# A change to a kernel

A Trainium2 kernel in raw Bass. Each change is traced through the code before it is run; then its result is given, and at the end why.

## The inputs

The reference program's inputs, by name, type and shape:

~~~text
L0_attn_x: float32 [1, 2048, 128]
L0_attn_Wq: float32 [128, 1024]
L0_attn_Wk: float32 [128, 1024]
L0_attn_Wv: float32 [128, 1024]
L0_attn_Wo: float32 [1024, 128]
L0_attn_W_feat: float32 [64, 128]
L0_ffn_Wr1: float32 [128, 32]
L0_ffn_br1: float32 [32]
L0_ffn_Wr2: float32 [32, 8]
L0_ffn_br2: float32 [8]
L0_ffn_Ws1: float32 [128, 512]
L0_ffn_bs1: float32 [512]
L0_ffn_Ws2: float32 [512, 128]
L0_ffn_bs2: float32 [128]
L0_ffn_We1: float32 [8, 128, 512]
L0_ffn_be1: float32 [8, 512]
L0_ffn_We2: float32 [8, 512, 128]
L0_ffn_be2: float32 [8, 128]
~~~

## The kernel

This version passes the check below. Parts that the changes do not touch are left out, as marked.

~~~python
from contextlib import ExitStack
import concourse.bass as bass
import concourse.mybir as mybir
F32 = mybir.dt.float32
F32R = mybir.dt.float32r
U32 = mybir.dt.uint32
I32 = mybir.dt.int32
ALU = mybir.AluOpType
ACT = mybir.ActivationFunctionType
AX = mybir.AxisListType
P = 128
HD = 64
NF = 128
HG = 4
NCHUNK = 16
UNIT = 4
TU = UNIT * P
EV = HD + 1
LN_EPS = 1e-5
EPS = 1e-6
def build(nc, x, Wq, Wk, Wv, Wo, W_feat, Wr1, br1, Wr2, br2, Ws1, bs1, Ws2, bs2, We1, be1, We2, be2, out):
    T, C = x.shape[1], x.shape[2]
    H = Wq.shape[1] // HD
    NG = H // HG
    GW = HG * HD
    NU = NCHUNK // UNIT
    R = Wr1.shape[1]
    E, _, I = We1.shape
    IB = I // P
    TOP = 2
    TILES = TOP * NCHUNK + E - 1
    SHIFT = P.bit_length() - 1
    RING = 3
# ... lines 34 to 36 left out
    x_slots = nc.dram_tensor("x_slots", (TILES * P, C), F32, kind="Internal").ap()
    y_slots = nc.dram_tensor("y_slots", (TILES * P, C), F32, kind="Internal").ap()
    with ExitStack() as ctx:
        def sb(name, shape, dt=F32):
            return ctx.enter_context(nc.sbuf_tensor(name, shape, dt))
        def sem(name):
            return ctx.enter_context(nc.semaphore(name))
# ... lines 44 to 49 left out
        mean_var = sb("mean_var", [P, NCHUNK, 2])
        rstd = sb("rstd", [P, NCHUNK])
        minus_half = sb("minus_half", [P, NCHUNK])
        minus_mean = sb("minus_mean", [P, NCHUNK])
        w_raw = sb("w_raw", [P, 3, GW])
        w_hi = sb("w_hi", [P, 3, GW], F32R)
# ... lines 56 to 66 left out
        places, used = {}, 0
        for name, size in (("probs", HG * P), ("k_tok", HG * NF), ("state", 2 * HG * EV), ("y", HG * HD), ("yT", 2 * P)):
            places[name] = slice(used, used + size)
            used += size
        small = sb("small", [P, used])
# ... lines 72 to 97 left out
        before = sb("before", [P, P])
# ... lines 99 to 116 left out
        EARLY = E + 1 - 4 * TU // I
        stack_hi = e1_hi[:, EARLY:, :].rearrange("p e i -> p (e i)").rearrange("p (s h t) -> p s h t", s=2, h=2)
        stack_lo = e1_lo[:, EARLY:, :].rearrange("p e i -> p (e i)").rearrange("p (s h t) -> p s h t", s=2, h=2)
        s1_rows = sb("s1_rows", [P, P])
        s1_b = sb("s1_b", [P, IB])
        e1_b = sb("e1_b", [P, E, I])
        squares = e1_b[:, 0:2, :]
        e2 = sb("e2", [P, E + 1, IB, C])
        acc = xn
        x_ring = sb("x_ring", [P, RING, C])
        y_ring = sb("y_ring", [P, RING, C])
        got = e1_raw[:, :, :].rearrange("p a (b k c) -> p (a b) k c", b=2, k=TOP)
        bank = [ctx.enter_context(nc.psum_tensor(f"bank{i}", [P, 512], F32)) for i in range(8)]
        PROJ, VY, FEAT, SCORE, KTOK, OUT, STATE = bank[0], bank[1], bank[2:4], bank[4], bank[5], bank[6], bank[7]
        x_in = [sem(f"x_in{i}") for i in range(NU)]
        w_in = [sem("wq_in"), sem("wk_in"), sem("wv_in")]
        wo_in, wf_in = sem("wo_in"), sem("wf_in")
        r_in, b_in, e2_in, bd_in, e1b_in = sem("r_in"), sem("b_in"), sem("e2_in"), sem("bd_in"), sem("e1b_in")
        e1_in = [sem("e1_in0"), sem("e1_in1")]
        out_done = sem("out_done")
        consts_done = sem("consts_done")
        bd_zero = sem("bd_zero")
        half_done = sem("half_done")
        var_done, eps_done, pow_done, rstd_done = sem("var_done"), sem("eps_done"), sem("pow_done"), sem("rstd_done")
        r_split = sem("r_split")
        w_hi_done = [sem("wq_hi_done"), sem("wk_hi_done"), sem("wv_hi_done")]
        w_split = [sem("wq_split"), sem("wk_split"), sem("wv_split")]
        hi_done = sem("hi_done")
        e1_split, late_split = sem("e1_split"), sem("late_split")
        xn_done, xn_half_done = sem("xn_done"), sem("xn_half_done")
        xt_ready, xhi_done, xlo_done = sem("xt_ready"), sem("xhi_done"), sem("xlo_done")
        dve = sem("dve")
        rh_ready, rh_done, lg_ready = sem("rh_ready"), sem("rh_done"), sem("lg_ready")
        lg_done, ex_done, d_done, e2x_done = sem("lg_done"), sem("ex_done"), sem("d_done"), sem("e2x_done")
        w_done, wt_ready, wt_done = sem("w_done"), sem("wt_ready"), sem("wt_done")
        wf_high, wf_split = sem("wf_high"), sem("wf_split")
        proj_ready = sem("proj_ready")
        q_high, q_low, squared, sq_high = sem("q_high"), sem("q_low"), sem("squared"), sem("sq_high")
        sq_low = [sem("sq0_low"), sem("sq1_low")]
        feat_ready, phi_done = sem("feat_ready"), sem("phi_done")
        score_ready, masked = sem("score_ready"), sem("masked")
        ktok_ready, ktok_done = sem("ktok_ready"), sem("ktok_done")
        outp_ready, y_done = sem("outp_ready"), sem("y_done")
        vy_ready, v_done, yt_ready, yt_done = sem("vy_ready"), sem("v_done"), sem("yt_ready"), sem("yt_done")
        den_done, lgs_done = sem("den_done"), sem("lgs_done")
        st_ready, st_done, s_added = sem("st_ready"), sem("st_done"), sem("s_added")
        chosen_done, rank_ready, rank_done, slots_done = sem("chosen_done"), sem("rank_ready"), sem("rank_done"), sem("slots_done")
        experts_done, zeroed = sem("experts_done"), sem("zeroed")
        scattered = [sem(f"scattered{u}") for u in range(NU)]
        tile_in = [sem(f"tile_in{i}") for i in range(RING)]
        h_ready, h_done = sem("h_ready"), sem("h_done")
        o_ready, o_done = sem("o_ready"), sem("o_done")
        t_ready, t_hi, t_lo = sem("t_ready"), sem("t_hi"), sem("t_lo")
        l1_ready, l1_biased, l1_done = sem("l1_ready"), sem("l1_biased"), sem("l1_done")
        ht_ready, ht_done = sem("ht_ready"), sem("ht_done")
        l2_ready, l2_done = sem("l2_ready"), sem("l2_done")
# ... lines 173 to 177 left out
        FEAT_AHEAD, PROJ_AHEAD = 4, 5
        KEPT = NCHUNK + FEAT_AHEAD
        def group_0(step, after, between):
            for i in range(-PROJ_AHEAD, NCHUNK):
                step(0, i, (0, KEPT))
                between(i)
            after(0)
        def slot_kept(step):
            step(1, -1, (KEPT, NG * NCHUNK))
        def other_groups(eng, step, after, between, first_chunk):
            slots = (KEPT, NG * NCHUNK)
            first_chunk()
            with eng.Fori(1, NG - 1) as g:
                for i in range(NCHUNK):
                    step(g, i, slots)
                after(g)
            for i in range(NCHUNK):
                step(NG - 1, i, slots)
                between(i)
            after(NG - 1)
        def proj_bank(i):
            return SCORE if i < 0 and (i + PROJ_AHEAD) % 2 else PROJ
        def ahead(g, i, by, slots):
            return not isinstance(g, int) or slots[0] <= g * NCHUNK + i + by < slots[1]
        HEADS = ((slice(0, HD), 0), (slice(HD, P), 1))
        def nothing(i):
            pass
        L1_AHEAD, X_AHEAD, LOAD_AHEAD = 2, RING, 2 * RING
        assert TILES > 2 * LOAD_AHEAD
        def over_tiles(eng, turn, shared_end, attention_start):
            for s in range(-LOAD_AHEAD, RING):
                turn(s, s % RING, s // RING)
                if s == -L1_AHEAD:
                    shared_end()
            with eng.Fori(1, (TILES - LOAD_AHEAD) // RING) as r:
                for k in range(RING):
                    turn(r * RING + k, k, r)
            for s in range(TILES - LOAD_AHEAD, TILES):
                turn(s, s % RING, s // RING)
                if s == TILES - 1 - L1_AHEAD:
                    attention_start()
        def within(s, by):
            return not isinstance(s, int) or 0 <= s + by < TILES
        RESPLIT = {9: (0, 14), 11: (1, 16), 12: (2, 16)}
        GATHERS = {i: (i // 3 * 4 + 2, i // 3 * 4 + 3) if i % 3 == 2 else (i // 3 * 4 + i % 3,) for i in range(NCHUNK // 4 * 3)}
        GATES = {12: (0,), 13: (1,), 14: (2, 3)}
        POOL_PARTS = tuple((u * UNIT, (u + 1) * UNIT) for u in range(NU - 1))
        DVE_PARTS = ((NCHUNK - UNIT, NCHUNK - 1), (NCHUNK - 1, NCHUNK))
        ROUTER = {-5: (0, 1), -4: (2, 3)}
        LOGITS = {-3: (0, 1), -2: (2,), -1: (3,)}
        RANK_STEP = 5
        WEIGHTS_STEP = NCHUNK - 2
        ZERO_DMAS = -(-TILES // NCHUNK)
        @block.sync
        def _(sp):
            for u in range(NU):
                sp.dma_start(x_sb[:, u * UNIT:(u + 1) * UNIT, :], x_d[:, u * UNIT:(u + 1) * UNIT, :]).then_inc(x_in[u], 16)
            for j, (src, arrived) in enumerate(((Wq, w_in[0]), (Wk, w_in[1]), (Wv, w_in[2]))):
                sp.dma_start(w_raw[:, j, :], src[:, 0:GW]).then_inc(arrived, 16)
            sp.wait_ge(bd_zero, 1)
            sp.dma_start(wr1[:, 0:R], Wr1).then_inc(r_in, 16)
            sp.dma_start(br1_c[:, :], br1.rearrange("(r a) -> r a", a=1)).then_inc(r_in, 16)
            sp.dma_start(wr2[0:R, :], Wr2).then_inc(r_in, 16)
            sp.dma_start(wr2[R:R + 1, :], br2.rearrange("(a e) -> a e", a=1)).then_inc(r_in, 16)
            sp.dma_start(wf_raw[0:HD, 0, :], W_feat).then_inc(wf_in, 16)
            sp.dma_start(wf_raw[HD:P, 1, :], W_feat).then_inc(wf_in, 16)
            sp.dma_start(wo[:, :, :], Wo.rearrange("(b p) c -> p b c", p=P)).then_inc(wo_in, 16)
            for j, src in enumerate((Wq, Wk, Wv)):
                sp.wait_ge(w_split[j], 1)
                sp.dma_start(w_raw[:, j, :], src[:, GW:2 * GW]).then_inc(w_in[j], 16)
            def first_layer(e):
                if e >= EARLY + 2:
                    sp.wait_ge(late_split, e - 1 - EARLY)
                elif e >= 2:
                    sp.wait_ge(e1_split, e - 1)
                sp.dma_start(e1_raw[:, e % 2, :], Ws1 if e == 0 else We1[e - 1]).then_inc(e1_in[e % 2], 16)
            first_layer(0)
            first_layer(1)
# ... lines 256 to 279 left out
            def turn(s, k, r):
                if within(s, LOAD_AHEAD):
                    if not isinstance(s, int) or s >= -X_AHEAD:
                        sp.wait_ge(t_ready, s + (X_AHEAD + 1))
                    sp.dma_start(x_ring[:, k, :], x_by_tile[:, bass.ds(s + LOAD_AHEAD, 1), :]).then_inc(tile_in[k], 16)
                if within(s, 0):
                    sp.wait_ge(l2_done, s + 1)
                    sp.dma_start(y_by_tile[:, bass.ds(s, 1), :], y_ring[:, k, :]).then_inc(stored[k], 16)
            over_tiles(sp, turn, lambda: None, lambda: None)
            with sp.Fori(1, NG - 1) as g:
                for j, src in enumerate((Wq, Wk, Wv)):
                    sp.wait_ge(w_split[j], g + 1)
                    sp.dma_start(w_raw[:, j, :], src[:, bass.ds((g + 1) * GW, GW)]).then_inc(w_in[j], 16)
            for parts, complete in ((POOL_PARTS, pool_res_done), (DVE_PARTS, res_done)):
                for j, (first, upto) in enumerate(parts):
                    sp.wait_ge(complete, j + 1)
                    sp.dma_start(out_d[:, first:upto, :], x_sb[:, first:upto, :]).then_inc(out_done, 16)
            sp.wait_ge(out_done, 16 * (len(POOL_PARTS) + len(DVE_PARTS)))
        @block.gpsimd
        def _(pool):
            nc.gpsimd.memset(ident[:, :], 0.0).then_inc(consts_done, 1)
            pool.wait_ge(consts_done, 1)
            nc.gpsimd.affine_select(out=ident[:, :], in_=ident[:, :], compare_op=ALU.not_equal, fill=1.0, base=0,
                                    pattern=[[-1, P]], channel_multiplier=1).then_inc(consts_done, 1)
            nc.gpsimd.memset(minus_half[:, :], -0.5)
            nc.gpsimd.memset(s1_rows[:, :], 0.0)
            nc.gpsimd.memset(wr1[:, :], 0.0).then_inc(bd_zero, 1)
            nc.gpsimd.memset(ones[:, :], 1.0)
            nc.gpsimd.memset(before[:, :], 1.0)
            nc.gpsimd.iota(iota_t[:, :, :], pattern=[[1, TILES], [0, E - 1]], base=0, channel_multiplier=0,
                           allow_small_or_imprecise_dtypes=True)
            nc.gpsimd.iota(iota_e[:, :, :], pattern=[[0, NCHUNK], [1, E]], base=0, channel_multiplier=0,
                           allow_small_or_imprecise_dtypes=True)
            nc.gpsimd.memset(causal[:, :], 1.0).then_inc(consts_done, 1)
            pool.wait_ge(consts_done, 3)
            nc.gpsimd.affine_select(out=causal[:, :], in_=causal[:, :], compare_op=ALU.is_ge, fill=0.0, base=0,
                                    pattern=[[1, P]], channel_multiplier=-1)
            for u in range(NU):
                part = slice(u * UNIT, (u + 1) * UNIT)
                pool.wait_ge(var_done, u + 1)
                nc.gpsimd.tensor_scalar(rstd[:, part], mean_var[:, part, 1], LN_EPS, None, ALU.add).then_inc(eps_done, 1)
                pool.wait_ge(eps_done, u + 1)
                nc.gpsimd.tensor_tensor(rstd[:, part], rstd[:, part], minus_half[:, part], ALU.pow).then_inc(pow_done, 1)
            nc.gpsimd.affine_select(out=before[:, :], in_=before[:, :], compare_op=ALU.is_gt, fill=0.0, base=0,
                                    pattern=[[1, P]], channel_multiplier=-1).then_inc(consts_done, 1)
            splits = [0]
            def split(hi, lo, raw):
                nc.gpsimd.tensor_copy(hi, raw).then_inc(hi_done, 1)
                splits[0] += 1
                pool.wait_ge(hi_done, splits[0])
                return nc.gpsimd.tensor_tensor(lo, raw, hi.bitcast(F32), ALU.subtract)
            pool.wait_ge(r_in, 64)
            split(wr1_hi, wr1_lo, wr1[:, :]).then_inc(r_split, 1)
            nc.gpsimd.memset(v1[:, :, :, :, HD:EV], 1.0).then_inc(consts_done, 1)
            pool.wait_ge(r_split, 1)
            pool.wait_ge(consts_done, 5)
            def step(g, i, slots):
                if ahead(g, i, PROJ_AHEAD, slots):
                    s = (i + PROJ_AHEAD) % 2
                    slot_end = g * NCHUNK + (i + PROJ_AHEAD + 1)
                    def low(rows, h):
                        return nc.gpsimd.tensor_tensor(stack_lo[rows, s, h, :], squares[rows, s, :],
                                                       stack_hi[rows, s, h, :].bitcast(F32), ALU.subtract)
                    if not isinstance(slot_end, int) or slot_end > 1:
                        pool.wait_ge(sq_low[0], slot_end - 1)
                        pool.wait_ge(sq_low[1], slot_end - 1)
                    pool.wait_ge(sq_high, slot_end * 2 - 1)
                    low(slice(HD, P), 0).then_inc(sq_low[0], 1)
                    if i >= 0:
                        pool.wait_ge(sq_low[0], slot_end)
                        pool.wait_ge(sq_high, slot_end * 2)
                        low(slice(0, HD), 1).then_inc(sq_low[1], 1)
            def scatter(k, n):
                nc.gpsimd.indirect_dma_start(x_slots, bass.IndirectOffsetOnAxis(ap=slot[:, k, n:n + 1], axis=0),
                                             xn[:, n, :], None).then_inc(scattered[n // UNIT], 16)
            SCATTER_STEP = RANK_STEP + 3
            def first_layer(e):
                pool.wait_ge(e1_in[e % 2], 16 * (e // 2 + 1))
                split(e1_hi[:, e, :], e1_lo[:, e, :], e1_raw[:, e % 2, :]).then_inc(e1_split, 1)
            def between(i):
                if -1 <= i < EARLY + 1:
                    pool.wait_ge(sq_low[0], i + PROJ_AHEAD + 1)
                    pool.wait_ge(sq_low[1], i + PROJ_AHEAD + 1)
                if i == -1:
                    nc.gpsimd.memset(s_sum[:, :, :], 0.0).then_inc(consts_done, 1)
                    pool.wait_ge(consts_done, 6)
                if i == 0:
                    nc.gpsimd.memset(be2_bd[:, :, :], 0.0).then_inc(bd_zero, 1)
                    pool.wait_ge(bd_zero, 2)
                if 1 <= i < EARLY + 1:
                    first_layer(i - 1)
                    pool.wait_ge(e1_split, i)
                if i >= SCATTER_STEP:
                    if i == SCATTER_STEP:
                        pool.wait_ge(slots_done, 1)
                        pool.wait_ge(zeroed, 16 * ZERO_DMAS)
                    n = i - SCATTER_STEP
                    for m in range(n, NCHUNK if i == NCHUNK - 1 else n + 1):
                        for k in range(TOP):
                            scatter(k, m)
                    if i + 1 + PROJ_AHEAD < KEPT:
                        pool.wait_ge(scattered[n // UNIT], 16 * TOP * (n % UNIT + 1))
            def after(g):
                pass
            group_0(step, after, between)
            def gather_chunks(i):
                for n in GATHERS.get(i, ()):
                    if n == 0:
                        for k in range(RING):
                            pool.wait_ge(stored[k], 16 * (TILES // RING))
                    if n >= 4:
                        pool.wait_ge(combined, n - 3)
                    for k in range(TOP):
                        nc.gpsimd.indirect_dma_start(got[:, n % 4, k, :], None, y_slots,
                                                     bass.IndirectOffsetOnAxis(ap=slot[:, k, n:n + 1], axis=0)).then_inc(gathered[n % 4], 16)
                for n in GATHERS.get(i, ()):
                    pool.wait_ge(gathered[n % 4], 16 * TOP * (n // 4 + 1))
            slot_kept(step)
            other_groups(pool, step, after, gather_chunks, lambda: None)
            for j, (first, upto) in enumerate(POOL_PARTS):
                part = slice(first, upto)
                pool.wait_ge(g_done, j + 1)
                pool.wait_ge(s_added, (NG - 1) * NCHUNK + upto)
                nc.gpsimd.tensor_tensor(s_sum[:, part, :], s_sum[:, part, :], acc[:, part, :], ALU.mult).then_inc(pool_m_done, 1)
                pool.wait_ge(pool_m_done, j + 1)
                nc.gpsimd.tensor_tensor(x_sb[:, part, :], x_sb[:, part, :], s_sum[:, part, :], ALU.add).then_inc(pool_res_done, 1)
        @block.tensor
        def _(pe):
            def mm3(dst, l_hi, l_lo, r_hi, r_lo, start=True, stop=True):
                nc.tensor.matmul(dst, l_hi, r_hi, start=start, stop=False)
                nc.tensor.matmul(dst, l_hi, r_lo, start=False, stop=False)
                return nc.tensor.matmul(dst, l_lo, r_hi, start=False, stop=stop)
# ... lines 412 to 419 left out
            def step(g, i, slots):
# ... lines 421 to 437 left out
                def feature(h):
                    j = n + FEAT_AHEAD
                    s = (i + FEAT_AHEAD) % 2
                    if h == 0:
                        pe.wait_ge(q_low, j + 1)
                    pe.wait_ge(sq_low[h], j + 1)
                    if not isinstance(j, int) or j > 0:
                        pe.wait_ge(phi_done, j * 2 + (h - 1))
                    mm3(FEAT[h][:, :], wf_hi[:, h, :], wf_lo[:, h, :], stack_hi[:, s, h, :],
                        stack_lo[:, s, h, :]).then_inc(feat_ready, 1)
                def project():
                    b = (i + PROJ_AHEAD) % UNIT
                    t0 = (i + PROJ_AHEAD) % NCHUNK // UNIT * TU
                    if b == 0 and t0 == 0:
                        pe.wait_ge(w_split[0], g + (i + PROJ_AHEAD) // NCHUNK + 1)
                    if b == 2 and t0 == 0:
                        pe.wait_ge(w_split[1], g + (i + PROJ_AHEAD) // NCHUNK + 1)
                    if i >= 2 - PROJ_AHEAD:
                        left = n + (PROJ_AHEAD if i >= 0 else PROJ_AHEAD - 1)
                        pe.wait_ge(q_low, left)
                    cols = slice(b % 2 * P, b % 2 * P + P)
                    mm3(proj_bank(i)[:, :], w_hi[:, b // 2, cols], w_lo[:, b // 2, cols], xT_hi[:, t0:t0 + TU],
                        xT_lo[:, t0:t0 + TU]).then_inc(proj_ready, 1)
                def values():
                    j = (i + FEAT_AHEAD) % NCHUNK
                    if j == 0:
                        pe.wait_ge(w_split[2], g + (i + FEAT_AHEAD) // NCHUNK + 1)
                    if i > -FEAT_AHEAD:
                        pe.wait_ge(v_done, n + FEAT_AHEAD)
                    last = mm3(VY[:, 0:GW], xT_hi[:, j * P:(j + 1) * P], xT_lo[:, j * P:(j + 1) * P],
                               w_hi[:, 2, :], w_lo[:, 2, :])
                    last.then_inc(vy_ready, 1)
# ... lines 470 to 515 left out
            def output(g, i, dst):
                pe.wait_ge(yt_done, g * NCHUNK + (i + 1))
                for p in range(2):
                    last = nc.tensor.matmul(dst[:, 384:384 + C], yT[:, p, :], wo[:, bass.ds(g * 2 + p, 1), :],
                                            start=(p == 0), stop=(p == 1))
                last.then_inc(st_ready, 1)
            def after(g):
                if not isinstance(g, int) or g > 0:
                    output(g, NCHUNK - 1, OUT)
# ... lines 525 to 555 left out
            def shared_first(u):
                for b in range(IB):
                    if u == 0 and b == 1:
                        output(0, NCHUNK - 1, OUT)
                    if u > 0:
                        pe.wait_ge(h_done, (u - 1) * IB + b + 1)
                    cols = slice(b * P, (b + 1) * P)
                    t = slice(u * TU, (u + 1) * TU)
                    mm3(bank[b][:, :], e1_hi[:, 0, cols], e1_lo[:, 0, cols], xT_hi[:, t], xT_lo[:, t]).then_inc(h_ready, 1)
            def shared_second(u):
                pe.wait_ge(h_done, (u + 1) * IB)
                if u >= 2:
                    pe.wait_ge(o_done, u - 1)
                dst = bank[4 + u % 2]
                nc.tensor.matmul(dst[:, :], wtokT[:, :], be2_bd[:, u * UNIT:(u + 1) * UNIT, :], start=True,
                                 stop=False, skip_group_check=True)
                for c in range(UNIT):
                    for b in range(IB):
                        last = nc.tensor.matmul(dst[:, c * P:(c + 1) * P], hid[:, u % 2, b, c * P:(c + 1) * P],
                                                e2[:, E, b, :], start=False, stop=(b == IB - 1), skip_group_check=True)
                last.then_inc(o_ready, 1)
# ... lines 577 to 593 left out
            def expert_of(k):
                return pe.snap(experts[k], min_val=0, max_val=E - 1)
            def turn(s, k, r):
                if within(s, 0):
                    if isinstance(s, int) and s == 0:
                        pe.wait_ge(o_done, NU)
                    pe.wait_ge(l1_done, s + 1)
# ... lines 601 to 603 left out
                if within(s, X_AHEAD):
                    if not isinstance(s, int) or s > -X_AHEAD:
                        pe.wait_ge(t_lo, s + X_AHEAD)
                    pe.wait_ge(tile_in[k], (r + X_AHEAD // RING + 1) * 16)
# ... lines 608 to 629 left out
        def _(act):
            def normalise(u):
                act.wait_ge(rstd_done, u + 1)
                for n in range(u * UNIT + UNIT // 2, (u + 1) * UNIT):
                    last = nc.scalar.activation(xn[:, n, :], x_sb[:, n, :], ACT.Identity, bias=minus_mean[:, n:n + 1],
                                                scale=rstd[:, n:n + 1])
                last.then_inc(xn_half_done, 1)
            def high_part(u):
                act.wait_ge(xt_ready, u + 1)
                nc.scalar.copy(xT_hi[:, u * TU:(u + 1) * TU], bank[u][:, :]).then_inc(xhi_done, 1)
            normalise(0)
            normalise(1)
            high_part(0)
            normalise(2)
            act.wait_ge(w_in[0], 16)
            nc.scalar.copy(w_hi[:, 0, :], w_raw[:, 0, :]).then_inc(w_hi_done[0], 1)
            high_part(1)
            normalise(3)
            high_part(2)
            high_part(3)
            for j in range(1, 3):
                act.wait_ge(w_in[j], 16)
                nc.scalar.copy(w_hi[:, j, :], w_raw[:, j, :]).then_inc(w_hi_done[j], 1)
            act.wait_ge(r_in, 64)
            router_bank = [bank[5], bank[6], bank[7], bank[5]]
            def step(g, i, slots):
                n = g * NCHUNK + i
                if i in RESPLIT and (not isinstance(g, int) or g == 0):
                    j, readers = RESPLIT[i]
                    act.wait_ge(w_in[j], g * 16 + 32)
                    act.wait_ge(vy_ready if j == 2 else proj_ready, g * NCHUNK + readers)
                    nc.scalar.copy(w_hi[:, j, :], w_raw[:, j, :]).then_inc(w_hi_done[j], 1)
                if 0 <= i < NCHUNK - 1:
                    act.wait_ge(ktok_ready, g * (NCHUNK - 1) + (i + 1))
                    nc.scalar.copy(k_tok[:, :, :], KTOK[:, :]).then_inc(ktok_done, 1)
                def features(h):
                    b, u = i % UNIT, (i + FEAT_AHEAD) // UNIT % 2
                    act.wait_ge(feat_ready, n * 2 + (2 * FEAT_AHEAD + h + 1))
                    nc.scalar.activation(phi[:, u, b // 2, b % 2 * 2 + h, :], FEAT[h][:, :], ACT.Exp).then_inc(phi_done, 1)
                def values():
                    act.wait_ge(vy_ready, n + FEAT_AHEAD + 1)
                    if i >= 0:
                        act.wait_ge(yt_ready, n + 1)
                    if i == -FEAT_AHEAD:
                        act.wait_ge(consts_done, 5)
                    nc.scalar.copy(v1[:, (i + FEAT_AHEAD) // UNIT % 2, i % UNIT, :, 0:HD],
                                   VY[:, 0:GW].rearrange("p (h d) -> p h d", d=HD)).then_inc(v_done, 1)
                if ahead(g, i, PROJ_AHEAD, slots):
                    s = (i + PROJ_AHEAD) % 2
                    act.wait_ge(proj_ready, n + PROJ_AHEAD + 1)
                    nc.scalar.activation(squares[HD:P, s, :], proj_bank(i)[0:HD, :], ACT.Square)
                    nc.scalar.activation(squares[0:HD, s, :], proj_bank(i)[HD:P, :], ACT.Square).then_inc(squared, 1)
                    act.wait_ge(squared, n + PROJ_AHEAD + 1)
                    nc.scalar.copy(stack_hi[HD:P, s, 0, :], squares[HD:P, s, :]).then_inc(sq_high, 1)
                    nc.scalar.copy(stack_hi[0:HD, s, 1, :], squares[0:HD, s, :]).then_inc(sq_high, 1)
                    if i >= 0:
                        for rows, h in HEADS:
                            last = nc.scalar.copy(stack_hi[rows, s, h, :], proj_bank(i)[rows, :])
                        last.then_inc(q_high, 1)
                if i < 0 and ahead(g, i, FEAT_AHEAD, slots):
                    values()
                if ahead(g, i, FEAT_AHEAD, slots):
                    features(0)
                    features(1)
                    if i >= 0:
                        values()
                if i >= 0:
                    act.wait_ge(yt_ready, n + 1)
                    nc.scalar.copy(yT[:, :, :], VY[:, GW:2 * GW]).then_inc(yt_done, 1)
            def after(g):
                pass
            def between(i):
                for u in ROUTER.get(i, ()):
                    act.wait_ge(rh_ready, u + 1)
                    nc.scalar.activation(hr[0:R, u * TU:(u + 1) * TU], router_bank[u][0:R, :], ACT.Relu,
                                         bias=br1_c[:, :]).then_inc(rh_done, 1)
                if i == WEIGHTS_STEP:
                    act.wait_ge(wt_ready, 1)
                    nc.scalar.copy(wtokT[:, :], KTOK[:, 0:P])
                    nc.scalar.copy(s1_b[:, :], KTOK[:, P:P + IB]).then_inc(wt_done, 1)
                if i == 1:
                    act.wait_ge(lgs_done, 1)
                    nc.scalar.activation(gate[:, :, :], gate[:, :, :], ACT.Exp).then_inc(ex_done, 1)
                if i == 3:
                    act.wait_ge(d_done, 1)
                    nc.scalar.activation(row2[:, :], row2[:, :], ACT.Exp, scale=0.5).then_inc(e2x_done, 1)
            group_0(step, after, between)
            act.wait_ge(wt_done, 1)
            for u in range(NU):
                for b in range(IB):
                    act.wait_ge(h_ready, u * IB + b + 1)
                    nc.scalar.activation(hid[:, u % 2, b, :], bank[b][:, :], ACT.Silu,
                                         bias=s1_b[:, b:b + 1]).then_inc(h_done, 1)
            def turn(s, k, r):
                if within(s, 0):
                    act.wait_ge(ht_ready, s + 1)
                    for half in range(2):
                        b = slice(half * IB // 2, (half + 1) * IB // 2)
                        nc.scalar.copy(hT_tile[:, b, :], bank[4][:, b.start * P:b.stop * P]).then_inc(ht_done, 1)
                if within(s, X_AHEAD):
                    act.wait_ge(t_ready, s + (X_AHEAD + 1))
                    nc.scalar.copy(xg_hi[:, k, :], bank[3][:, 0:P]).then_inc(t_hi, 1)
                if within(s, L1_AHEAD):
                    kk = (k + L1_AHEAD) % RING
                    act.wait_ge(l1_biased, s + (L1_AHEAD + 1))
                    nc.scalar.activation(h_tile[:, kk, :], h_tile[:, kk, :], ACT.Silu).then_inc(l1_done, 1)
            over_tiles(act, turn, lambda: None, lambda: None)
            slot_kept(step)
            def gate_steps(i):
                for u in GATES.get(i, ()):
                    act.wait_ge(combined, (u + 1) * UNIT)
                    part = slice(u * UNIT, (u + 1) * UNIT)
                    nc.scalar.activation(acc[:, part, :], acc[:, part, :], ACT.Silu).then_inc(g_done, 1)
            other_groups(act, step, after, gate_steps, lambda: None)
        @block.vector
        def _(vec):
            chain = [0]
            def link(ins):
                chain[0] += 1
                ins.then_inc(dve, 1)
                vec.wait_ge(dve, chain[0])
            nc.vector.memset(wf_raw[HD:P, 0, :], -0.5)
            nc.vector.memset(wf_raw[0:HD, 1, :], -0.5)
            nc.vector.memset(hr[R:R + 1, :], 1.0).then_inc(half_done, 1)
            def moments(u):
                vec.wait_ge(x_in[u], 16)
                for n in range(u * UNIT, (u + 1) * UNIT):
                    last = nc.vector.bn_stats(stats[:, n, :], x_sb[:, n, :])
                link(last)
                for n in range(u * UNIT, (u + 1) * UNIT):
                    last = nc.vector.bn_aggr(mean_var[:, n, :], stats[:, n, :])
                last.then_inc(var_done, 1)
            def scale(u):
                part = slice(u * UNIT, (u + 1) * UNIT)
                vec.wait_ge(pow_done, u + 1)
                nc.vector.scalar_tensor_tensor(minus_mean[:, part], mean_var[:, part, 0], -1.0, rstd[:, part],
                                               ALU.mult, ALU.mult).then_inc(rstd_done, 1)
                for n in range(u * UNIT, u * UNIT + UNIT // 2):
                    last = nc.vector.tensor_scalar(xn[:, n, :], x_sb[:, n, :], mean_var[:, n, 0:1], rstd[:, n:n + 1],
                                                   ALU.subtract, ALU.mult)
                last.then_inc(xn_done, 1)
            def low_part(u):
                vec.wait_ge(xhi_done, u + 1)
                t = slice(u * TU, (u + 1) * TU)
                nc.vector.tensor_tensor(xT_lo[:, t], bank[u][:, :], xT_hi[:, t].bitcast(F32),
                                        ALU.subtract).then_inc(xlo_done, 1)
            moments(0)
            moments(1)
            scale(0)
            moments(2)
# ... lines 780 to 783 left out
            scale(3)
            vec.wait_ge(w_hi_done[0], 1)
            nc.vector.tensor_tensor(w_lo[:, 0, :], w_raw[:, 0, :], w_hi[:, 0, :].bitcast(F32),
                                    ALU.subtract).then_inc(w_split[0], 1)
            for u in range(1, NU):
# ... lines 789 to 794 left out
            for j in range(1, 3):
                vec.wait_ge(w_hi_done[j], 1)
                nc.vector.tensor_tensor(w_lo[:, j, :], w_raw[:, j, :], w_hi[:, j, :].bitcast(F32),
                                        ALU.subtract).then_inc(w_split[j], 1)
            def step(g, i, slots):
                n = g * NCHUNK + i
                if i in RESPLIT and (not isinstance(g, int) or g == 0):
                    j = RESPLIT[i][0]
                    vec.wait_ge(w_hi_done[j], g + 2)
                    nc.vector.tensor_tensor(w_lo[:, j, :], w_raw[:, j, :], w_hi[:, j, :].bitcast(F32),
                                            ALU.subtract).then_inc(w_split[j], 1)
                if i >= 0:
                    vec.wait_ge(score_ready, n + 1)
                    nc.vector.tensor_tensor(probs[:, :, :], SCORE[:, :].rearrange("p (h q) -> p h q", q=P),
                                            causal[:, :].unsqueeze(1).to_broadcast([P, HG, P]), ALU.mult).then_inc(masked, 1)
                def stack_q():
                    s = (i + PROJ_AHEAD) % 2
                    if i < 0:
                        vec.wait_ge(squared, n + PROJ_AHEAD + 1)
                        for rows, h in HEADS:
                            last = nc.vector.tensor_copy(stack_hi[rows, s, h, :], proj_bank(i)[rows, :])
                        last.then_inc(q_high, 1)
                    vec.wait_ge(q_high, n + PROJ_AHEAD + 1)
                    for rows, h in HEADS:
                        last = nc.vector.tensor_tensor(stack_lo[rows, s, h, :], proj_bank(i)[rows, :],
                                                       stack_hi[rows, s, h, :].bitcast(F32), ALU.subtract)
                    last.then_inc(q_low, 1)
                if i < 0 and ahead(g, i, PROJ_AHEAD, slots):
                    stack_q()
                    s = (i + PROJ_AHEAD) % 2
                    vec.wait_ge(sq_high, (n + PROJ_AHEAD + 1) * 2)
                    nc.vector.tensor_tensor(stack_lo[0:HD, s, 1, :], squares[0:HD, s, :],
                                            stack_hi[0:HD, s, 1, :].bitcast(F32), ALU.subtract).then_inc(sq_low[1], 1)
                if i >= 0:
                    vec.wait_ge(outp_ready, n + 1)
                    o = OUT[:, 0:HG * EV].rearrange("p (h e) -> p h e", e=EV)
                    nc.vector.tensor_scalar(den[:, :], o[:, :, HD], NF * EPS, None, ALU.add).then_inc(den_done, 1)
                    vec.wait_ge(den_done, n * 2 + 1)
                    nc.vector.reciprocal(den[:, :], den[:, :]).then_inc(den_done, 1)
                    vec.wait_ge(den_done, n * 2 + 2)
                    nc.vector.tensor_tensor(y[:, :, :], o[:, :, 0:HD], den[:, :].unsqueeze(2).to_broadcast([P, HG, HD]),
                                            ALU.mult).then_inc(y_done, 1)
                    if ahead(g, i, PROJ_AHEAD, slots):
                        stack_q()
                    vec.wait_ge(st_ready, g * (NCHUNK + 1) + (i + 1))
                    if i > 0:
                        gather(i - 1, STATE)
                    if i < NCHUNK - 1:
                        new, old = state[:, (i + 1) % 2, :, :], state[:, i % 2, :, :]
                        delta = STATE[:, 0:HG * EV].rearrange("p (h e) -> p h e", e=EV)
                        if i == 0:
                            nc.vector.tensor_copy(new, delta).then_inc(st_done, 1)
                        else:
                            vec.wait_ge(st_done, g * (NCHUNK - 1) + i)
                            nc.vector.tensor_tensor(new, delta, old, ALU.add).then_inc(st_done, 1)
            def gather(i, src):
                nc.vector.tensor_tensor(s_sum[:, i, :], src[:, 384:384 + C], s_sum[:, i, :], ALU.add).then_inc(s_added, 1)
            def after(g):
                vec.wait_ge(st_ready, g * (NCHUNK + 1) + (NCHUNK + 1))
                gather(NCHUNK - 1, OUT)
            def bc(a, k=E):
                return a.unsqueeze(2).to_broadcast([P, NCHUNK, k])
            def between(i):
# ... lines 858 to 862 left out
                if i == 0:
                    vec.wait_ge(lg_done, 1)
                    link(nc.vector.tensor_reduce(row1[:, :], gate[:, :, :], AX.X, ALU.max))
                    nc.vector.tensor_tensor(gate[:, :, :], gate[:, :, :], bc(row1[:, :]), ALU.subtract).then_inc(lgs_done, 1)
                if i == 2:
                    vec.wait_ge(ex_done, 1)
                    link(nc.vector.tensor_reduce(row1[:, :], gate[:, :, :], AX.X, ALU.add))
                    link(nc.vector.reciprocal(row1[:, :], row1[:, :]))
                    link(nc.vector.tensor_tensor(gate[:, :, :], gate[:, :, :], bc(row1[:, :]), ALU.mult))
                    for n in range(NCHUNK):
                        last = nc.vector.max(top[:, n, :], gate[:, n, :])
                    link(last)
                    nc.vector.tensor_tensor(row2[:, :], top[:, :, 1], top[:, :, 0], ALU.subtract).then_inc(d_done, 1)
                if i == 3:
                    for n in range(NCHUNK):
                        last = nc.vector.max_index(top_at[:, n, :], top[:, n, :], gate[:, n, :])
                    link(last)
                    link(nc.vector.tensor_copy(top_e[:, :, :], top_at[:, :, 0:2]))
                if i == 4:
                    vec.wait_ge(e2x_done, 1)
                    link(nc.vector.tensor_scalar(row1[:, :], row2[:, :], 1.0, None, ALU.add))
                    link(nc.vector.reciprocal(tp[:, 0, :], row1[:, :]))
                    nc.vector.tensor_tensor(tp[:, 1, :], tp[:, 0, :], row2[:, :], ALU.mult)
                    for k in range(TOP):
                        last = nc.vector.tensor_tensor(chosen[:, k, :, :], iota_e[:, :, :], bc(top_e[:, :, k]), ALU.is_equal)
                    link(last)
                    nc.vector.tensor_tensor(wtmp[:, :, :], chosen[:, 0, :, :], chosen[:, 1, :, :], ALU.add).then_inc(chosen_done, 1)
                if i == RANK_STEP:
                    vec.wait_ge(rank_ready, 1)
                    nc.vector.tensor_copy(ranks[:, :, :, :], KTOK[:, 0:2 * P]).then_inc(rank_done, 1)
                    vec.wait_ge(rank_done, 1)
                    for e in range(E):
                        last = nc.vector.tensor_tensor_scan(upto[:, :, e], ones[:, 0:NCHUNK], ranks[:, 1, :, e], 0.0,
                                                            ALU.mult, ALU.add)
                    link(last)
                    link(nc.vector.tensor_scalar(count_i[:, :], upto[:, NCHUNK - 1, :], float(P - 1), None, ALU.add))
                    link(nc.vector.tensor_scalar(count_i[:, :], count_i[:, :], SHIFT, None, ALU.arith_shift_right))
# ... lines 900 to 913 left out
                if i == RANK_STEP + 3:
# ... lines 915 to 920 left out
                    link(last)
                    nc.vector.tensor_tensor(wtok[:, :, :], chosen[:, 0, :, :], chosen[:, 1, :, :], ALU.add).then_inc(w_done, 1)
            vec.wait_ge(consts_done, 5)
            group_0(step, after, between)
# ... lines 925 to 931 left out
            def expert_sum(u):
                vec.wait_ge(scattered[u], 16 * TOP * UNIT)
                vec.wait_ge(o_ready, u + 1)
                nc.vector.tensor_tensor(acc[:, u * UNIT:(u + 1) * UNIT, :],
                                        bank[4 + u % 2][:, :].rearrange("p (n c) -> p n c", c=C),
                                        bs2_b[:, :].unsqueeze(1).to_broadcast([P, UNIT, C]), ALU.add).then_inc(o_done, 1)
            for u in range(NU - 1):
                expert_sum(u)
            vec.wait_ge(experts_done, 1)
            vec.wait_ge(e1b_in, 16)
            def turn(s, k, r):
                if within(s, L1_AHEAD):
                    kk = (k + L1_AHEAD) % RING
                    of = nc.vector.value_load(expert[0:1, bass.ds(s + L1_AHEAD, 1)], min_val=0, max_val=E - 1)
                    vec.wait_ge(l1_ready, s + (L1_AHEAD + 1))
                    nc.vector.tensor_tensor(h_tile[:, kk, :], bank[kk][:, :], e1_b[:, bass.ds(of, 1), :], ALU.add).then_inc(l1_biased, 1)
                if within(s, X_AHEAD):
                    vec.wait_ge(t_hi, s + (X_AHEAD + 1))
# ... lines 950 to 958 left out
            def finish(j):
                first, upto = DVE_PARTS[j]
                part = slice(first, upto)
                vec.wait_ge(s_added, (NG - 1) * NCHUNK + upto)
                nc.vector.tensor_tensor(s_sum[:, part, :], s_sum[:, part, :], acc[:, part, :], ALU.mult).then_inc(m_done, 1)
                vec.wait_ge(m_done, j + 1)
                nc.vector.tensor_tensor(x_sb[:, part, :], x_sb[:, part, :], s_sum[:, part, :], ALU.add).then_inc(res_done, 1)
            def combine(i):
                for n in GATHERS.get(i - 1, ()):
                    vec.wait_ge(gathered[n % 4], 16 * TOP * (n // 4 + 1))
                    link(nc.vector.scalar_tensor_tensor(acc[:, n, :], got[:, n % 4, 0, :], tp[:, 0, n:n + 1],
                                                        acc[:, n, :], ALU.mult, ALU.add))
                    nc.vector.scalar_tensor_tensor(acc[:, n, :], got[:, n % 4, 1, :], tp[:, 1, n:n + 1],
                                                   acc[:, n, :], ALU.mult, ALU.add).then_inc(combined, 1)
                if i == NCHUNK - 1:
                    vec.wait_ge(g_done, NU)
                    finish(0)
            other_groups(vec, step, after, combine, lambda: None)
            finish(1)
NAMES = ['L0_attn_x', 'L0_attn_Wq', 'L0_attn_Wk', 'L0_attn_Wv', 'L0_attn_Wo', 'L0_attn_W_feat',
         'L0_ffn_Wr1', 'L0_ffn_br1', 'L0_ffn_Wr2', 'L0_ffn_br2', 'L0_ffn_Ws1', 'L0_ffn_bs1', 'L0_ffn_Ws2',
         'L0_ffn_bs2', 'L0_ffn_We1', 'L0_ffn_be1', 'L0_ffn_We2', 'L0_ffn_be2']
def kernel(**inputs):
# ... lines 982 to 986 left out
    for name in NAMES:
        a = np.ascontiguousarray(inputs[name])
        arrays[name] = a
        args.append(nc.dram_tensor(name, a.shape, mybir.dt.from_np(a.dtype), kind="ExternalInput").ap())
    shape = arrays['L0_attn_x'].shape
    out = nc.dram_tensor("out", shape, F32, kind="ExternalOutput").ap()
# ... lines 993 to 995 left out
~~~

## The check

Each version is built for the chip and then run in the instruction-level simulator with its race detector on. The run must end, and the outputs must be finite and agree with the reference within bounds. A version can fail by a data race, a semaphore race, a deadlock, NaN or inf, wrong values, a read of memory that it has not written, or a refusal by the build. The simulator fills memory that was never written with NaN and refuses most reads of bytes that still belong to an earlier tile.

## Change 1, to the kernel above

~~~diff
--- before.py
+++ after.py
@@ -137,7 +137,7 @@
         consts_done = sem("consts_done")
         bd_zero = sem("bd_zero")
         half_done = sem("half_done")
-        var_done, eps_done, pow_done, rstd_done = sem("var_done"), sem("eps_done"), sem("pow_done"), sem("rstd_done")
+        var_done, pow_done, rstd_done = sem("var_done"), sem("pow_done"), sem("rstd_done")
         r_split = sem("r_split")
         w_hi_done = [sem("wq_hi_done"), sem("wk_hi_done"), sem("wv_hi_done")]
         w_split = [sem("wq_split"), sem("wk_split"), sem("wv_split")]
@@ -151,7 +151,8 @@
         w_done, wt_ready, wt_done = sem("w_done"), sem("wt_ready"), sem("wt_done")
         wf_high, wf_split = sem("wf_high"), sem("wf_split")
         proj_ready = sem("proj_ready")
-        q_high, q_low, squared, sq_high = sem("q_high"), sem("q_low"), sem("squared"), sem("sq_high")
+        q_high, q_low, squared = sem("q_high"), sem("q_low"), sem("squared")
+        sq_high = [sem("sq0_high"), sem("sq1_high")]
         sq_low = [sem("sq0_low"), sem("sq1_low")]
         feat_ready, phi_done = sem("feat_ready"), sem("phi_done")
         score_ready, masked = sem("score_ready"), sem("masked")
@@ -317,8 +318,6 @@
             for u in range(NU):
                 part = slice(u * UNIT, (u + 1) * UNIT)
                 pool.wait_ge(var_done, u + 1)
-                nc.gpsimd.tensor_scalar(rstd[:, part], mean_var[:, part, 1], LN_EPS, None, ALU.add).then_inc(eps_done, 1)
-                pool.wait_ge(eps_done, u + 1)
                 nc.gpsimd.tensor_tensor(rstd[:, part], rstd[:, part], minus_half[:, part], ALU.pow).then_inc(pow_done, 1)
             nc.gpsimd.affine_select(out=before[:, :], in_=before[:, :], compare_op=ALU.is_gt, fill=0.0, base=0,
                                     pattern=[[1, P]], channel_multiplier=-1).then_inc(consts_done, 1)
@@ -331,6 +330,10 @@
             pool.wait_ge(r_in, 64)
             split(wr1_hi, wr1_lo, wr1[:, :]).then_inc(r_split, 1)
             nc.gpsimd.memset(v1[:, :, :, :, HD:EV], 1.0).then_inc(consts_done, 1)
+            for j in range(1, 3):
+                pool.wait_ge(w_in[j], 16)
+                nc.gpsimd.tensor_copy(w_hi[:, j, :], w_raw[:, j, :]).then_inc(w_hi_done[j], 1)
+            pool.wait_ge(w_hi_done[2], 1)
             pool.wait_ge(r_split, 1)
             pool.wait_ge(consts_done, 5)
             def step(g, i, slots):
@@ -343,11 +346,11 @@
                     if not isinstance(slot_end, int) or slot_end > 1:
                         pool.wait_ge(sq_low[0], slot_end - 1)
                         pool.wait_ge(sq_low[1], slot_end - 1)
-                    pool.wait_ge(sq_high, slot_end * 2 - 1)
+                    pool.wait_ge(sq_high[0], slot_end)
                     low(slice(HD, P), 0).then_inc(sq_low[0], 1)
                     if i >= 0:
                         pool.wait_ge(sq_low[0], slot_end)
-                        pool.wait_ge(sq_high, slot_end * 2)
+                        pool.wait_ge(sq_high[1], slot_end)
                         low(slice(0, HD), 1).then_inc(sq_low[1], 1)
             def scatter(k, n):
                 nc.gpsimd.indirect_dma_start(x_slots, bass.IndirectOffsetOnAxis(ap=slot[:, k, n:n + 1], axis=0),
@@ -647,9 +650,6 @@
             normalise(3)
             high_part(2)
             high_part(3)
-            for j in range(1, 3):
-                act.wait_ge(w_in[j], 16)
-                nc.scalar.copy(w_hi[:, j, :], w_raw[:, j, :]).then_inc(w_hi_done[j], 1)
             act.wait_ge(r_in, 64)
             router_bank = [bank[5], bank[6], bank[7], bank[5]]
             def step(g, i, slots):
@@ -680,9 +680,9 @@
                     nc.scalar.activation(squares[HD:P, s, :], proj_bank(i)[0:HD, :], ACT.Square)
                     nc.scalar.activation(squares[0:HD, s, :], proj_bank(i)[HD:P, :], ACT.Square).then_inc(squared, 1)
                     act.wait_ge(squared, n + PROJ_AHEAD + 1)
-                    nc.scalar.copy(stack_hi[HD:P, s, 0, :], squares[HD:P, s, :]).then_inc(sq_high, 1)
-                    nc.scalar.copy(stack_hi[0:HD, s, 1, :], squares[0:HD, s, :]).then_inc(sq_high, 1)
+                    nc.scalar.copy(stack_hi[HD:P, s, 0, :], squares[HD:P, s, :]).then_inc(sq_high[0], 1)
                     if i >= 0:
+                        nc.scalar.copy(stack_hi[0:HD, s, 1, :], squares[0:HD, s, :]).then_inc(sq_high[1], 1)
                         for rows, h in HEADS:
                             last = nc.scalar.copy(stack_hi[rows, s, h, :], proj_bank(i)[rows, :])
                         last.then_inc(q_high, 1)
@@ -758,7 +758,9 @@
                 link(last)
                 for n in range(u * UNIT, (u + 1) * UNIT):
                     last = nc.vector.bn_aggr(mean_var[:, n, :], stats[:, n, :])
-                last.then_inc(var_done, 1)
+                link(last)
+                part = slice(u * UNIT, (u + 1) * UNIT)
+                nc.vector.tensor_scalar(rstd[:, part], mean_var[:, part, 1], LN_EPS, None, ALU.add).then_inc(var_done, 1)
             def scale(u):
                 part = slice(u * UNIT, (u + 1) * UNIT)
                 vec.wait_ge(pow_done, u + 1)
@@ -822,7 +824,8 @@
                 if i < 0 and ahead(g, i, PROJ_AHEAD, slots):
                     stack_q()
                     s = (i + PROJ_AHEAD) % 2
-                    vec.wait_ge(sq_high, (n + PROJ_AHEAD + 1) * 2)
+                    nc.vector.tensor_copy(stack_hi[0:HD, s, 1, :], squares[0:HD, s, :]).then_inc(sq_high[1], 1)
+                    vec.wait_ge(sq_high[1], n + PROJ_AHEAD + 1)
                     nc.vector.tensor_tensor(stack_lo[0:HD, s, 1, :], squares[0:HD, s, :],
                                             stack_hi[0:HD, s, 1, :].bitcast(F32), ALU.subtract).then_inc(sq_low[1], 1)
                 if i >= 0:
~~~

### Trace

1. The hunks, in order.
 - `eps_done` is dropped from the semaphores.
 - `sq_high` becomes a pair of semaphores.
 - Pool no longer adds LN_EPS to `mean_var` or waits on `eps_done`. It only applies `pow` to `rstd`.
 - Pool gains the copies `w_raw[:, j, :]` to `w_hi[:, j, :]` for j = 1, 2 and a wait on `w_hi_done[2]`.
 - Pool waits on `sq_high[0]` and `sq_high[1]` at `slot_end`.
 - ScalarE loses the two weight copies.
 - ScalarE's copy into `stack_hi[HD:P, s, 0]` increments `sq_high[0]`. Its copy into `stack_hi[0:HD, s, 1]` runs only for `i >= 0`.
 - VectorE's `moments` links `bn_aggr` and writes `rstd` with the epsilon added, incrementing `var_done`.
 - VectorE copies `stack_hi[0:HD, s, 1]` for `i < 0`, increments `sq_high[1]` and waits on it.

2. Is `rstd` ready for `pow`? `link(last)` waits for the last `bn_aggr` before `tensor_scalar` reads variances. The Trainium skill states that VectorE is strict FIFO and that a same-engine read after write needs a semaphore, and the link supplies one. `tensor_scalar` then writes four columns of `rstd` and increments `var_done`. Pool waits for `u + 1` before reading them. `scale(u)` waits for `pow_done` at `u + 1`, so its reads follow the in-place `pow`. The `part` of `moments` is local. Each `moments` call now makes two links, and `chain[0]` counts both, so the `dve` waits still match. No printed wait on `eps_done` remains.

3. Does `pow` lose the completion of `minus_half`? The removed wait was on the epsilon addition. `pool.wait_ge(consts_done, 3)` still stands between the memset of `minus_half` and the loop. The third increment is on a later Pool memset, and each Q7 core executes its own 16 partitions in instruction order. `pow` reads the same partition on the same core, so the cross-core hazard does not arise. This closes.

4. The moved weight copies. `w_in[1]` and `w_in[2]` reach 16 from the first loads, which are queued on SP before it waits for `bd_zero`. Pool raises `bd_zero` early. The `r_in` loads follow, so Pool's wait for 64 is met without any weight copy. Pool then copies, VectorE waits `w_hi_done[j] >= 1`, forms `w_lo` and raises `w_split[j]` to 1. Only then does SP reload `w_raw[:, j, :]`, taking `w_in[j]` to 32. No cycle appears.

5. Can ScalarE's later copy overtake Pool's? At i = 11, j = 1, ScalarE waits `w_in[1] >= 32` and `proj_ready >= 16`. The 32 follows `w_split[1] >= 1`, which follows Pool's increment. The same chain holds for j = 2 at i = 12. Both the writes to `w_hi` and the increments are ordered. Pool's wait on `w_hi_done[2] >= 1` cannot be met by ScalarE first. The F32R output is the kind that Pool's `split` already writes from an F32 input, and neither operand is PSUM, so the new copy is legal for GpSimd.

6. `sq_high[0]` is incremented once per slot by ScalarE only. At i = -5, `slot_end` is 1; at i = 0 it is 6; at the kept step (g = 1, i = -1) it is 21; the last slot brings NG * NCHUNK. Pool's waits match the counts.

7. Buffers of the new VectorE copy. `stack_q` waits `squared >= n + PROJ_AHEAD + 1`, so both halves of `squares` are written. For i = -3, s = 0, the old content is slot 0. ScalarE's `features(1)` at i = -4 waits `feat_ready >= 2`, before it can produce the `squared` value 3. VectorE therefore overwrites only after the matmuls have read slot 0. The new read of `squares` is followed by `sq_low[1]`, which the feature matmul and then ScalarE wait on before reuse. The copy and its subtraction have the `sq_high[1]` wait between them. The values and memory are sound if that wait means what it says.

8. Does it? `sq_high[1]` has two producers: VectorE for slots 0 to 4 (i = -5 to -1), ScalarE for slots 5 to 19, VectorE for slot 20, ScalarE afterwards. At i = -1, VectorE copies slot 4 and waits for 5, with 4 standing before it. If ScalarE's increment for slot 5 arrives before this copy completes, 5 is met by the wrong increment.

9. What holds ScalarE's slot 5 increment back? ScalarE at i = 0 waits `ktok_ready >= 1`, `proj_ready >= 6` and its own `squared >= 6`. `project()` at i = 0 has `left = 0 + 5` and waits `q_low >= 5`. VectorE raises `q_low` to 5 on the last instruction of `stack_q`, which it issues before the new `tensor_copy` of `stack_hi[0:HD, s, 1, :]`. So `q_low` is too early to cover the copy.

10. Is there another edge? At i = -1, ScalarE's `features(1)` waits `feat_ready >= 8`; that is feature j = 3, which needs `sq_low[1] >= 4`, the previous slot. The fifth `sq_low[1]` is awaited by feature j = 4, in TensorE's step 0. It would order ScalarE only if TensorE ran `feature(1)` before `project()` or before the k_tok transposes. The call order is in omitted lines and is not settled here. ScalarE's printed order for `i >= 0` is k_tok, projection, features, then values. That consumer order is at least consistent with `project()` preceding `feature(1)`.

11. The same pattern returns at the kept slot. VectorE (g = 1, i = -1) waits `sq_high[1] >= 21` after its own copy. ScalarE at g = 1, i = 0 waits `proj_ready >= 22`, which needs `q_low >= 21`, again before the copy. `ahead(1, -1, FEAT_AHEAD, ...)` is 19 and false, so no feature wait intervenes there.

12. Do the neighbouring two-producer semaphores show the same gap? `q_high` goes from VectorE to ScalarE, but VectorE waits `q_high >= 5` before producing `q_low` 5, so ScalarE's sixth follows. For `sq_low[1]`, Pool at slot 5 first waits `sq_low[1] >= 5`. Both are closed by printed lines, whereas `sq_high[1]` has no such printed line.

13. Handover from ScalarE to VectorE: slot 19's `sq_high[1]` increment precedes `squared` 21 on ScalarE's strict FIFO queue. VectorE waits for that, so this direction is closed. Pool's wait for 6 follows its wait for `sq_low[1] >= 5`, so it sees the true sixth increment.

14. The normalisation and weight moves close, and the memory order closes apart from `sq_high[1]`. The only open place is the wait for 5 at i = -1, repeated for 21. On the printed lines, ScalarE's increment is unordered with it, since `q_low` is raised one instruction too early. The forecast is a semaphore race, with a pass remaining if the omitted TensorE order places `feature(1)` first.

Verdict before the run: it fails with a semaphore race (chance of passing: 42 in 100).

### Result

The version failed with a semaphore race.

~~~text
SemaphoreRace: Activation (I-4432) increments semaphore 156:sq1_high from 5 to 6 and is not ordered after DVE (I-5744)'s wait for it >= 5, which can be met by DVE (I-5742) (incremented it to 5) and also by this update: on hardware the wait may pass after either.
~~~

## Why change 1 failed

Another version passed the same check. Against the failing version:

~~~diff
--- before.py
+++ after.py
@@ -350,7 +350,7 @@
                     low(slice(HD, P), 0).then_inc(sq_low[0], 1)
                     if i >= 0:
                         pool.wait_ge(sq_low[0], slot_end)
-                        pool.wait_ge(sq_high[1], slot_end)
+                        pool.wait_ge(sq_high[1], slot_end - (PROJ_AHEAD if isinstance(g, int) and g == 0 else PROJ_AHEAD + 1))
                         low(slice(0, HD), 1).then_inc(sq_low[1], 1)
             def scatter(k, n):
                 nc.gpsimd.indirect_dma_start(x_slots, bass.IndirectOffsetOnAxis(ap=slot[:, k, n:n + 1], axis=0),
@@ -824,8 +824,7 @@
                 if i < 0 and ahead(g, i, PROJ_AHEAD, slots):
                     stack_q()
                     s = (i + PROJ_AHEAD) % 2
-                    nc.vector.tensor_copy(stack_hi[0:HD, s, 1, :], squares[0:HD, s, :]).then_inc(sq_high[1], 1)
-                    vec.wait_ge(sq_high[1], n + PROJ_AHEAD + 1)
+                    link(nc.vector.tensor_copy(stack_hi[0:HD, s, 1, :], squares[0:HD, s, :]))
                     nc.vector.tensor_tensor(stack_lo[0:HD, s, 1, :], squares[0:HD, s, :],
                                             stack_hi[0:HD, s, 1, :].bitcast(F32), ALU.subtract).then_inc(sq_low[1], 1)
                 if i >= 0:
~~~

`sq_high[1]` has two producers. For `i < 0` VectorE increments it on `nc.vector.tensor_copy(stack_hi[0:HD, s, 1, :], ...)`; for `i >= 0` ScalarE does. At `i = -1` VectorE's copy (I-5742) brings it to 5 and VectorE waits for 5 (I-5744). ScalarE's increment at `i = 0` (I-4432, 5 to 6) needs `proj_ready >= 6`, whose `project()` needs `q_low >= 5`. The last instruction of `stack_q()` raises `q_low`, before the copy. The message says that no other path orders I-4432 after the wait. With 4 counted, either increment meets `>= 5`: that rule is the message's. In the original kernel ScalarE alone incremented `sq_high`.

Hunk 2 cures it: `link(...)` waits on `dve`, which VectorE alone raises. ScalarE is then the only producer of `sq_high[1]`, so hunk 1 rebases Pool's wait: 6 - 5 = 1 at group 0, `i = 0`; 22 - 6 = 16 at group 1, `i = 0`, after 15 ScalarE increments in slots 5 to 19.

A chip could be harmed (not run). If ScalarE's increment came first, the subtraction could read `stack_hi` before the copy landed, and the Trainium skill says that same-engine read after write is unsafe on VectorE without a semaphore. ScalarE's path passes matmuls and squares, so such timing is unlikely.

The trace in hindsight. Steps 8 and 9 decided it: two producers of `sq_high[1]`, and `q_low` at 5 raised before the copy. The recounted values hold: `q_low >= 5`, `proj_ready >= 6`, `feat_ready >= 8`, and 21 and 22 at the kept slot. Step 10 rested on the left-out TensorE call order and inferred it only from ScalarE's order; the message settles that no such path orders ScalarE's increment after the wait. The second place, the wait for 21 in step 11, is likely the same fault but the message does not name it. The passing version has it in neither place, since VectorE no longer touches `sq_high[1]`.

To carry over. When part of a semaphore's increments move to another engine, check at each handover that the new producer's first increment is ordered after the old producer's last wait, or after the increments that this wait counts. A signal raised just before the moved instruction, as `q_low` is here, does not order it.
